# A change to a kernel

A Trainium2 kernel in raw Bass. Each change is traced through the code before it is run; then its result is given, and at the end why.

## The inputs

The reference program's inputs, by name, type and shape:

~~~text
L0_attn_a_x: float32 [4, 1024, 128]
L0_attn_a_Wk: float32 [128, 128]
L0_attn_a_Wq: float32 [128, 128]
L0_attn_a_Wv: float32 [128, 128]
L0_attn_a_Wo: float32 [128, 128]
L0_attn_a_bo: float32 [128]
L0_attn_a_kln_w: float32 [8]
L0_attn_a_kln_b: float32 [8]
L0_attn_a_qln_w: float32 [8]
L0_attn_a_qln_b: float32 [8]
L0_attn_b_ternary_factor_u: float32 [1024, 128]
L0_attn_b_ternary_factor_v: float32 [1024, 128]
L0_ffn_ln1_g: float32 [128]
L0_ffn_ln1_b: float32 [128]
L0_ffn_attn_w: float32 [128, 128]
L0_ffn_ln2_g: float32 [128]
L0_ffn_ln2_b: float32 [128]
L0_ffn_gate_w: float32 [8, 128]
L0_ffn_gate_proj: float32 [8, 512, 128]
L0_ffn_up_proj: float32 [8, 512, 128]
L0_ffn_down_proj: float32 [8, 128, 512]
~~~

## The kernel

This version passes the check below. Parts that the changes do not touch are left out, as marked.

~~~python
from contextlib import ExitStack
import concourse.bass as bass
from concourse import mybir
F32 = mybir.dt.float32
F32R = mybir.dt.float32r
BF16 = mybir.dt.bfloat16
U32 = mybir.dt.uint32
I32 = mybir.dt.int32
ALU = mybir.AluOpType
ACT = mybir.ActivationFunctionType
AX = mybir.AxisListType
P = 128
BATCH, SEQ, DIM = 4, 1024, 128
TILES = SEQ // P
ALL = BATCH * TILES
HALF = 512
EPS = 1e-5
HEADS, HD = 16, 8
GROUP = 4
GROUPS = HEADS // GROUP
STACK = P // GROUP
# ... lines 22 to 25 left out
BLOCKS = INTER // P
# ... lines 27 to 49 left out
    def __init__(self, eng, sem, base=0):
        self.eng, self.sem, self.base, self.n = eng, sem, base, 0
# ... lines 52 to 55 left out
def row_moments(dve, link, stats, mean, spread, work, tiles, spread_twice=None):
# ... lines 57 to 59 left out
    link(dve.scalar_tensor_tensor(out=work, in0=work, scalar=0.25, in1=work, op0=ALU.mult, op1=ALU.mult))
    link(dve.tensor_tensor(spread, stats[:, 0:tiles, 2], stats[:, 0:tiles, 5], ALU.add))
    link(dve.scalar_tensor_tensor(out=spread, in0=spread, scalar=1.0 / DIM, in1=work, op0=ALU.mult, op1=ALU.add))
# ... lines 63 to 74 left out
def half_deviations(act, k, a):
    _, plain, twice = half_columns(a)
# ... lines 77 to 87 left out
def clear_semaphores(nc, sems, drained=True):
    with nc.Block(no_gpsimd_drain=not drained) as block:
        @block.gpsimd
        def _(pool):
# ... lines 92 to 98 left out
def setup_phase(nc, d, k):
    with ExitStack() as ctx, ExitStack() as phase:
        def sb(name, shape, dt=F32):
            return ctx.enter_context(nc.sbuf_tensor(name, shape, dt))
        sems = []
        def sem(name):
            sems.append(ctx.enter_context(nc.semaphore(name)))
            return sems[-1]
# ... lines 107 to 132 left out
        def _(sp):
# ... lines 134 to 150 left out
        def _(act):
# ... lines 152 to 162 left out
            act.copy(constant_row[:, P - 1:P], k["ln_cols"][:, 1:2]).then_inc(row_done, 1)
            act.wait_ge(gates_full, 1)
            act.copy(gained_w[:, DIM + EXPERTS:], gate_ps[:, 0:EXPERTS])
            act.copy(k["gate_bias"][:, :], gate_ps[:, EXPERTS:2 * EXPERTS]).then_inc(gates_done, 1)
            act.wait_ge(folded_full, 1)
            act.copy(plain_w[:, DIM:DIM + EXPERTS], gate_ps[:, 2 * EXPERTS:3 * EXPERTS]).then_inc(folded_done, 1)
# ... lines 169 to 171 left out
            act.copy(k["head_w"][:, :], weight_ps[:, 0:HEAD_COLS]).then_inc(copied, 1)
        @block.gpsimd
        def _(pool):
# ... lines 175 to 202 left out
        def _(dve):
# ... lines 204 to 235 left out
        def _(pe):
# ... lines 237 to 260 left out
        clear_semaphores(nc, sems)
def attention_phase(nc, d, k):
    RINGS = 6
    HALVES_OF = 2
# ... lines 265 to 271 stand in the diff
    ROUTE = EARLY * EXPERTS
    COLS = GTOK * DIM
    STEPS = ((0, 3), (3, 6), (6, 9), (9, 12), (12, 14), (14, 16))
    STEP_TILES = 3
    HEAD_STAGES, EARLY_UNITS = 5, 12
    MASKED_OUTS = 2
    with ExitStack() as ctx, ExitStack() as phase:
        def sb(name, shape, dt=F32):
            return ctx.enter_context(nc.sbuf_tensor(name, shape, dt))
        sems = []
        def sem(name):
            sems.append(ctx.enter_context(nc.semaphore(name)))
            return sems[-1]
# ... lines 285 to 295 left out
        v1, q_st, k_st = k["v1"], k["q_st"], k["k_st"]
# ... lines 297 to 299 left out
        oT = sb("a_oT", [P, SEQ])
# ... lines 301 to 330 left out
        o_acc = ctx.enter_context(nc.psum_tensor("a_o_acc", [P, SEQ], F32))
# ... lines 332 to 337 left out
        half_stats, half_var, half_dev, half_scaled = (sem(n) for n in ("a_half_stats", "a_half_var", "a_half_dev", "a_half_scaled"))
        plain_part, plain_done, early_summed, rows_kept, head_normed, head_taken, head_stats = (
            sem(n) for n in ("a_plain_part", "a_plain_done", "a_early_summed", "a_rows_kept", "a_head_normed", "a_head_taken", "a_head_stats"))
# ... lines 341 to 347 stand in the diff
        SCORE_PIECES = (((0, 0, HALF),), ((1, P, HALF),), ((0, HALF, SEQ),), ((1, HALF, SEQ),), ((2, 2 * P, HALF), (3, 3 * P, HALF)),
                        ((2, HALF, SEQ),), ((3, HALF, SEQ),), ((4, 4 * P, SEQ),), ((5, 5 * P, SEQ),), ((6, 6 * P, SEQ), (7, 7 * P, SEQ)))
        MAX_PIECES = (((0, 0, P), (1, 0, 2 * P)), ((2, 0, 3 * P),), ((3, 0, HALF),), ((4, 0, HALF),), ((5, 0, HALF),),
                      ((4, HALF, 5 * P), (5, HALF, 6 * P)), ((6, 0, HALF),), ((6, HALF, 7 * P),), ((7, 0, HALF),), ((7, HALF, SEQ),))
        SCORES = [(pieces, h) for pieces in SCORE_PIECES for h in range(GROUP)]
        MAXES = [(pieces, (h + GROUP // 2) % GROUP) for pieces in MAX_PIECES for h in range(GROUP)]
        assert len(SCORES) == SCORE_UNITS and len(MAXES) == MAX_UNITS
        DIAGONALS = {3: (0,), 7: (1,), 19: (2, 3), 31: (4,), 35: (5,), 39: (6, 7)}
        FIRST_HIGH = 8
        LOW_KEYS_DONE = 27
        KEYS_FROM = (0, 20)
# ... lines 359 to 369 stand in the diff
                   (2, 28): ("count", 0), (2, 31): ("route_blocks", 0), (2, 35): ("route_firsts", 0), (3, 1): ("route_places", 0),
                   (4, 10): ("early_table", 0)}
        SENT_AT = [(3, i) for i in range(9, SCORE_UNITS, 2)] + [(4, i) for i in range(0, SCORE_UNITS, 2)]
        def early_steps(stage, i):
            if (stage, i) in ONCE_AT:
                yield ONCE_AT[stage, i]
            if stage == 0 and i in (10, 14, 18, 22):
                yield "plain_rows", (10, 14, 18, 22).index(i)
# ... lines 378 to 386 left out
        def sequence(g, prev, prep, follows, stage=None):
            two_ahead, first = prep or g < HALVES_OF, follows and not prev
            begin, end, made = 6 if first else 0, 37, 0
            for i in range(SCORE_UNITS):
                yield "score", i
                if prev and follows and i == 0:
                    yield "spread_high", 0
                if g == 1 and i == 0:
                    yield "stack_keys", 3
                    yield "stack_queries", 3
                if first and i in (1, 3):
                    for n in range(HALVES_OF):
# ... lines 399 to 411 stand in the diff
                    upto = -(-MAX_UNITS * (i - begin + 1) // (end - begin + 1))
                    for n in range(made, upto):
                        yield "max", n
                        if n == MAXES_LOW - 1:
                            yield "shift", 0
# ... lines 417 to 438 stand in the diff
                if prep and g in (3, 0) and prev and i == 12:
                    for what in ("stack_keys", "stack_queries"):
                        yield what, (g + 2) % GROUPS
                if prev and g == 0 and 32 <= i <= 36:
                    yield ("add_x", 0) if i == 32 else ("out_stats", i - 33)
                if follows and i == 21:
                    yield "turn_low", 0
                if stage is not None:
                    yield from early_steps(stage, i)
        def stage_of(b, g):
            G = GROUPS * b + g - (GROUPS * BATCH - HEAD_STAGES)
# ... lines 450 to 457 left out
        class Units:
# ... lines 459 to 467 left out
            def wait_full(self, eng):
                eng.wait_ge(unit_full, self.b * UNITS_BATCH + self.n + 1)
            def wait_filled(self, eng, n):
                eng.wait_ge(unit_full, self.b * UNITS_BATCH + n + 1)
            def wait_emptied(self, eng, n):
                eng.wait_ge(unit_free[n % RINGS], self.b * (UNITS_BATCH // RINGS) + n // RINGS + 1)
# ... lines 474 to 478 left out
        def half_of(tile, n):
            return tile[:, n * HALF:(n + 1) * HALF]
        @block.sync
        def _(sp):
# ... lines 483 to 490 left out
            def spread(G, half):
# ... lines 492 to 494 left out
                for h in range(GROUP):
                    rows = head_rows(h)
                    sp.dma_start(k_apart[G % 2][rows, h, cols].bitcast(F32), kT[0][rows, cols].bitcast(F32)).then_inc(k_spread[half], 16)
            def group(u, b, g, prev, prep, follows, high=None, stage=None):
                G, keys, free = GROUPS * b + g, {}, {}
                for what, n in sequence(g, prev, prep, follows, stage):
                    if what in ("score", "keys", "queries", "next_keys", "next_queries", "max", "turn_low", "turn_high", "turn_out", "turn_tokens",
                                "project_out", "turn_z", "project", "head_turn", "head_product", "count"):
                        u.next()
                    if what == "score":
                        free[n] = u.n
                    elif what in ("keys", "next_keys"):
                        keys[n] = u.n
                        if what == "next_keys":
                            u.wait_emptied(sp, u.n)
                            spread(G + 1, n)
                    elif what == "spread_low":
                        u.wait_filled(sp, free[LOW_KEYS_DONE])
                        u.wait_emptied(sp, keys[0])
                        spread(G + 2, 0)
                    elif what == "spread_high":
                        u.wait_filled(sp, high[0])
                        u.wait_emptied(sp, high[1])
                        spread(G + 1, 1)
                return free[SCORE_UNITS - 1], keys.get(1)
            u = Units(0, 0)
            u.n += 3 + TILES + 2
            for half in range(HALVES_OF):
                u.wait_emptied(sp, u.n - 1 + half)
# ... lines 524 to 526 left out
            high = group(u, 0, 0, False, False, True)
            clear_sent("f2")
            for b in range(BATCH - 1):
                u = Units(b, UNITS_BEFORE)
                for g in (1, 2, 3):
                    high = group(u, b, g, True, True, True, high, stage_of(b, g))
                high = group(u, b + 1, 0, True, True, True, high, stage_of(b + 1, 0))
                high = [n - UNITS_BATCH for n in high]
            u = Units(BATCH - 1, UNITS_BEFORE + EARLY_UNITS)
            for g in (1, 2, 3):
                high = group(u, BATCH - 1, g, True, False, g < GROUPS - 1, high, stage_of(BATCH - 1, g))
            sp.wait_ge(rows_clear, 16 * 2 * len(CLEARED))
        @block.tensor
        def _(pe):
            def turn_tiles(u, src, tiles, *made):
# ... lines 542 to 545 left out
                mm.then_inc(unit_full, 1)
# ... lines 547 to 555 left out
            def project(u, t, z_made=()):
                out = u.next()
                u.wait_empty(pe, *z_made)
                pe.matmul(out[:, 0:3 * DIM], zT[:, t * P:(t + 1) * P], k["w_qkv"][:, :], start=True, stop=True).then_inc(unit_full, 1)
            def turn_keys(u, nb, g, n):
                pe.wait_ge(stack_ready, GROUPS * nb + g + 1)
                return turn_tiles(u, heads_of(k_st, g), tiles_of(n))
            def turn_queries(u, nb, g, n):
                pe.wait_ge(queries_ready, GROUPS * nb + g + 1)
                return turn_tiles(u, heads_of(q_st, g), tiles_of(n))
            def maxima_unit(u, G, n, stacks=()):
                pieces, h = MAXES[n]
                out, col = u.next(), 0
                u.wait_empty(pe, *stacks)
                if n in KEYS_FROM:
                    pe.wait_ge(k_spread[KEYS_FROM.index(n)], 16 * GROUP * (G + 1))
                for qt, k0, k1 in pieces:
                    mm = pe.matmul(out[:, col:col + k1 - k0], qT[G % 2][:, qt * P:(qt + 1) * P], k_apart[G % 2][:, h, k0:k1], start=True, stop=True)
                    col += k1 - k0
                mm.then_inc(unit_full, 1)
            def turn_shifted(u, G, g, n):
                pe.wait_ge(shift_ready, HALVES_OF * G + n + 1)
                return turn_tiles(u, heads_of(q_st, g), tiles_of(n))
            def scores(u, G, n, shifted=()):
                pieces, h = SCORES[n]
                out, col = u.next(), 0
                u.wait_empty(pe, *shifted)
                for j, q0, q1 in pieces:
# ... lines 584 to 611 stand in the diff
            def project_out(u, n, turned):
                out = u.next()
                u.wait_empty(pe, turned)
                for i, t in enumerate(tiles_of(n)):
                    mm = pe.matmul(out[:, i * P:(i + 1) * P], o_tokT[:, t * P:(t + 1) * P], k["w_o"][:, :], start=True, stop=True)
                mm.then_inc(unit_full, 1)
# ... lines 618 to 620 left out
            def head_product(u, i, turned):
                out = u.next()
                u.wait_empty(pe, turned)
# ... lines 624 to 626 left out
                mm.then_inc(unit_full, 1)
            def count(u):
                out = u.next()
                u.wait_empty(pe)
                pe.wait_ge(chosen_ready, 1)
                flat = chosen.rearrange("p t e -> p (t e)")
# ... lines 633 to 647 stand in the diff
                        next_stacks.append(turn_queries(u, (G + 2) // GROUPS, (g + 2) % GROUPS, n))
                    elif what == "next_keys":
                        turn_keys(u, b, ahead, n)
# ... lines 651 to 668 stand in the diff
                        project_out(u, n, turned[n])
                    elif what == "turn_z":
                        z_made.append(turn_z(u, b + 1, tiles_of(n)))
                    elif what == "project":
                        project(u, n, z_made if n == 0 else ())
                    elif what == "head_turn":
                        head_turned = head_turn(u, n)
                    elif what == "head_product":
# ... lines 677 to 683 stand in the diff
                project(u, t, (z_made[t],) if t in z_made else ())
            for i in range(HALVES_OF):
                turn_keys(u, 0, 0, i)
            stacks = [turn_queries(u, 0, 0, i) for i in range(HALVES_OF)]
            for what, n in opening():
                if what == "max":
                    maxima_unit(u, 0, n, stacks if n == 0 else ())
# ... lines 691 to 710 stand in the diff
        @block.scalar
        def _(act):
            def token_dev(nb):
                act.wait_ge(var_ready, 2 * nb)
                act.activation(dev[:, :], spread[:, :], ACT.Sqrt).then_inc(dev_ready, 1)
            def first_head_dev():
                act.wait_ge(first_var, 1)
                act.activation(qk_dev[:, :, :, 0:GROUP], qk_var[:, :, :, 0:GROUP], ACT.Sqrt).then_inc(first_dev, 1)
# ... lines 719 to 721 left out
            def empty_z(u, tiles):
                src = u.next()
                u.wait_full(act)
                act.copy(zT[:, tiles[0] * P:(tiles[-1] + 1) * P], src[:, 0:len(tiles) * P]).then_inc(u.free(), 1)
            def projected(u, t):
# ... lines 727 to 729 left out
                act.copy(v_next[:, t, :, :].rearrange("p h s -> p (h s)"), src[:, 2 * DIM:3 * DIM]).then_inc(u.free(), 1)
                return u.n
            def values(u, made):
                for n in made:
                    u.wait_emptied(act, n)
                act.copy(v1[:, :, :, 0:HD], v_next[:, :, :, :]).then_inc(v_ready, 1)
            def empty(u, dst):
                src = u.next()
                u.wait_full(act)
                act.copy(dst, src[:, :]).then_inc(u.free(), 1)
            def weights(u, n):
                pieces, h = SCORES[n]
                src, width = u.next(), sum(q1 - q0 for _, q0, q1 in pieces)
                to, off = prob_of(*pieces[0][0:2])
# ... lines 744 to 752 stand in the diff
                for j, t in enumerate(range(*STEPS[i])):
                    ins = act.activation(head_norm[:, j * DIM:(j + 1) * DIM], k["x"][:, t * DIM:(t + 1) * DIM], ACT.Identity,
                                         bias=k["x_away"][:, t:t + 1], scale=k["x_rstd"][:, twice + t:twice + t + 1])
                ins.then_inc(head_normed, 1)
# ... lines 757 to 767 left out
            def group(u, b, g, prev, prep, follows, projects=()):
                G, ahead = GROUPS * b + g, (g + 1) % GROUPS
                for what, n in sequence(g, prev, prep, follows, stage_of(b, g)):
                    if what == "score":
                        weights(u, n)
# ... lines 773 to 780 stand in the diff
                    elif what == "turn_z":
                        empty_z(u, range(n * HALF_T, (n + 1) * HALF_T))
                    elif what == "project":
                        projects = (*projects, projected(u, n))
                    elif what == "keys":
                        empty(u, half_of(kT[0], n))
                    elif what == "queries":
                        empty(u, half_of(qT[g % 2], n))
                    elif what == "turn_high":
                        empty(u, half_of(qmT[g % 2], 1))
                    elif what in ("next_keys", "next_queries", "max", "turn_out", "project_out"):
                        u.next()
                    elif what == "token_dev":
                        token_dev(b + 1)
                    elif what == "head_dev":
                        head_dev(b + 1)
                    elif what == "half_dev":
                        act.wait_ge(half_var, 1)
                        half_deviations(act, k, 0).then_inc(half_dev, 1)
                    elif what == "head_rows":
                        head_rows(n)
                    elif what == "head_turn":
                        head_turned_rows(u, n)
                    elif what in ("head_product", "count"):
                        u.next()
                    elif what == "second_dev":
                        act.wait_ge(second_var, 1)
                        act.activation(rstd2, spread2, ACT.Sqrt).then_inc(second_dev, 1)
                    elif what == "keep_rows":
                        keep_rows(n)
                return projects
# ... lines 812 to 822 left out
            for n in range(HALVES_OF):
                empty(u, half_of(qmT[0], n))
            group(u, 0, 0, False, False, True)
            for b in range(BATCH - 1):
                u = Units(b, UNITS_BEFORE)
                made = group(u, b, 1, True, True, True)
                for g in (2, 3):
                    group(u, b, g, True, True, True)
                group(u, b + 1, 0, True, True, True, made[-RINGS:])
# ... lines 832 to 839 stand in the diff
        def _(pool):
            def square(nb, a, heads=slice(0, HEADS)):
                one = qk[:, :, a, heads, :]
                pool.tensor_tensor(qk_sq[:, a, :, heads, :], one, one, ALU.mult).then_inc(squares_ready, 1)
# ... lines 844 to 852 left out
            def stack_keys(nb, g):
# ... lines 854 to 857 left out
                pool.wait_ge(rounded, GROUPS * nb + g)
                pool.tensor_tensor(ks[:, :, :, 2 * HD:3 * HD].bitcast(F32R), key, ks[:, :, :, 0:HD], ALU.subtract)
                pool.tensor_copy(ks[:, :, :, HD:2 * HD], ks[:, :, :, 0:HD]).then_inc(stack_ready, 1)
            def stack_queries(nb, g):
# ... lines 862 to 866 left out
                pool.wait_ge(queries_rounded, GROUPS * nb + g)
                pool.tensor_tensor(qs[:, :, :, HD:2 * HD].bitcast(F32R), query, qs[:, :, :, 0:HD], ALU.subtract)
                pool.tensor_copy(qs[:, :, :, 2 * HD:3 * HD], qs[:, :, :, 0:HD]).then_inc(queries_ready, 1)
            def keep(u, G, j, made):
                u.wait_emptied(pool, made)
                pool.tensor_tensor(steps[:, j:j + 1], ones_column, ones_column, ALU.add)
                at, off = prob_of(j, j * P)
                mine = at[:, :, j * P - off:(j + 1) * P - off]
                pool.affine_select(out=mine, in_=mine, compare_op=ALU.is_ge, fill=0.0, base=0, pattern=[[0, GROUP], [1, P]],
                                   channel_multiplier=-1).then_inc(kept, 1)
# ... lines 877 to 900 left out
            def group(u, b, g, prev, prep, follows, projects=()):
                G = GROUPS * b + g
                for what, n in sequence(g, prev, prep, follows, stage_of(b, g)):
                    if what == "score":
                        u.next()
                        for j in DIAGONALS.get(n, ()):
                            keep(u, G, j, u.n)
                    elif what in ("keys", "queries", "next_keys", "next_queries", "max", "turn_low", "turn_high", "turn_out", "turn_tokens", "project_out", "turn_z",
                                  "head_turn", "head_product", "count"):
                        u.next()
                    elif what == "project":
                        u.next()
                        projects = (*projects, u.n)
                    elif what == "square":
                        if n:
                            for made in projects[-RINGS:]:
                                u.wait_emptied(pool, made)
                        square(b + 1, n)
                    elif what == "affine":
                        affine(b + 1, n)
                    elif what == "stack_keys":
                        stack_keys(b + 1 if g in (2, 3) else b, n)
                    elif what == "stack_queries":
                        stack_queries(b + 1 if g in (2, 3) else b, n)
                    elif what == "plain_rows":
                        plain_rows(n)
                    elif what == "add_rows":
                        add_rows(n)
                    elif what == "send":
                        send(u, n)
                return projects
# ... lines 932 to 956 left out
        def _(dve):
# ... lines 958 to 960 left out
            def token_stats(link, nb):
                if not (isinstance(nb, int) and nb == 0):
                    dve.wait_ge(x_in, 16 * (BATCH - 1))
# ... lines 964 to 1020 left out
            def maxima_unit(u, n, masked_by):
                pieces, h = MAXES[n]
                src, col = u.next(), 0
                u.wait_full(dve)
                masks = any(k1 == (qt + 1) * P for qt, _, k1 in pieces)
                if masks:
                    masked_by.append(u.n)
                    if len(masked_by) > MASKED_OUTS:
                        u.wait_emptied(dve, masked_by[-1 - MASKED_OUTS])
                for qt, k0, k1 in pieces:
                    width = k1 - k0
                    scores = src[:, col:col + width]
                    masked = masked_out[(len(masked_by) - 1) % MASKED_OUTS][:, col:col + width]
                    col += width
                    if k1 < (qt + 1) * P:
                        ins = dve.tensor_reduce(first_max[:, qt % HALF_T, h:h + 1], scores, AX.X, ALU.max)
                        continue
                    ins = dve.tensor_tensor_reduce(out=masked, in0=scores, in1=k["mask"][:, HALF - width:HALF], scale=1.0,
                                                   scalar=MASKED, op0=ALU.add, op1=ALU.max, accum_out=maxima[:, qt, h:h + 1])
                ins.then_inc(u.free(), 1)
                return u.n
            def shift(u, link, g, n, made):
                u.wait_emptied(dve, made)
                mine, heads = slice(n * HALF_T, (n + 1) * HALF_T), slice(g * GROUP, (g + 1) * GROUP)
                hi, lo = q_st[:, mine, heads, 3 * HD], q_st[:, mine, heads, 3 * HD + 1]
# ... lines 1046 to 1050 left out
            def normalise(u, link, g, n):
                src = u.next()
                u.wait_full(dve)
                mine = slice(n * HALF_T, (n + 1) * HALF_T)
                o = src[:, :].rearrange("p (t h s) -> p t h s", t=HALF_T, s=STACK)
                link(dve.reciprocal(o_den[:, mine, :], o[:, :, :, HD]))
                dve.tensor_tensor(o_tok[:, mine, g * GROUP:(g + 1) * GROUP, :], o[:, :, :, 0:HD],
                                  o_den[:, mine, :].unsqueeze(3).broadcast_to([P, HALF_T, GROUP, HD]), ALU.mult).then_inc(u.free(), 1)
            def add_out(u, link, b, n):
# ... lines 1060 to 1065 left out
                dve.tensor_tensor(proj[:, n * HALF_T:(n + 1) * HALF_T, :], o, bo, ALU.add).then_inc(u.free(), 1)
# ... lines 1067 to 1081 left out
            def half_sums(link):
                dve.wait_ge(affine_done, 2 * BATCH)
# ... lines 1084 to 1105 left out
            def second_moments(u, link, made):
# ... lines 1107 to 1110 left out
                _, plain, twice = half_columns(0)
# ... lines 1112 to 1190 left out
            def group(u, link, b, g, prev, prep, follows, masked_by, head_made=()):
                ahead, projected = (g + 1) % GROUPS, []
                for what, n in sequence(g, prev, prep, follows, stage_of(b, g)):
                    if what == "max":
                        made = maxima_unit(u, n, masked_by)
                    elif what == "next_keys":
                        dve.wait_ge(k_spread[n], 16 * GROUP)
                        keep_turned(u, half_of(kT[0], n))
                    elif what == "next_queries":
                        keep_turned(u, half_of(qT[ahead % 2], n))
# ... lines 1201 to 1207 stand in the diff
                        add_x(u, link, b - 1, projected)
                    elif what == "out_stats":
                        out_stats(b - 1, n)
                    elif what in ("score", "keys", "queries", "turn_low", "turn_high", "turn_tokens", "turn_z", "project"):
# ... lines 1212 to 1250 left out
            dve.memset(v1[:, :, :, HD:HD + 1], 1.0).then_inc(cleared, 1)
# ... lines 1252 to 1270 left out
            for b in range(BATCH - 1):
                link, u = Link(dve, link_sem, before), Units(b, UNITS_BEFORE)
                for g in (1, 2, 3):
                    made = group(u, link, b, g, True, True, True, masked_by, made)
                made = group(u, link, b + 1, 0, True, True, True, masked_by, made)
                masked_by = [n - UNITS_BATCH for n in masked_by]
                before += link.n
            b = BATCH - 1
            link, u = Link(dve, link_sem, before), Units(b, UNITS_BEFORE + EARLY_UNITS)
# ... lines 1280 to 1287 stand in the diff
        clear_semaphores(nc, sems)
def moe_phase(nc, d, k, name, first_time, out_dram=None):
    GROUPS_ALL = ALL // GTOK
    HALF_GROUPS = GROUPS_ALL // HALVES
# ... lines 1292 to 1294 left out
    RAWS = 12
# ... lines 1296 to 1304 left out
    with ExitStack() as ctx, ExitStack() as phase:
        def sb(n, shape, dt=F32):
            return ctx.enter_context(nc.sbuf_tensor(f"{name}_{n}", shape, dt))
        sems = []
        def sem(n):
            sems.append(ctx.enter_context(nc.semaphore(f"{name}_{n}")))
            return sems[-1]
        def pair(n):
            return [ctx.enter_context(nc.psum_tensor(f"{name}_{n}{i}", [P, HALF], F32)) for i in range(2)]
# ... lines 1314 to 1361 left out
            sem(n) for n in ("link", "stats_done", "var_ready", "dev_ready", "scale_ready"))
# ... lines 1363 to 1408 left out
        def _(sp):
# ... lines 1410 to 1414 left out
            for c in range(CHUNKS if first_time else 0):
                e, mat, _ = chunk(c)
# ... lines 1417 to 1477 left out
        def _(pe):
            def turn_weight(c):
# ... lines 1480 to 1484 left out
                turned = raw[c % RAWS].rearrange("p (q n) -> p n q" if chunk(c)[1] == 2 else "p (n q) -> p n q", n=BLOCKS)
# ... lines 1486 to 1599 left out
        def _(act):
            def normalise(g):
                a = g // HALF_GROUPS
                twice = half_columns(a)[2].start - a * HALF_TILES
                if g - GROUPS_BEFORE >= 2:
                    act.wait_ge(turn_full, g - GROUPS_BEFORE - 1)
                for t in range(GTOK):
                    at = g * GTOK + t
                    ins = act.activation(norm[g % 2][:, t * DIM:(t + 1) * DIM], k["x"][:, at * DIM:(at + 1) * DIM], ACT.Identity,
                                         bias=k["x_away"][:, at:at + 1], scale=k["x_rstd"][:, twice + at:twice + at + 1])
                ins.then_inc(norm_ready, 1)
# ... lines 1611 to 1618 left out
            def weight_high(c):
                _, mat, cols = chunk(c)
                act.wait_ge(weight_full, c + 1)
                if mat == 2:
                    act.copy(w_down[:, cols], out[c % 2][:, :]).then_inc(down_taken, 1)
                else:
                    act.copy(w_hi[mat][:, cols], out[c % 2][:, :]).then_inc(weight_hi, 1)
# ... lines 1626 to 1658 left out
            def high_rows(b):
# ... lines 1660 to 1662 left out
                act.copy(t_hi[b % TURNS][:, :], t32[b % TURNS][:, :]).then_inc(t_hi_ready, 1)
            def copy_turned(b):
# ... lines 1665 to 1668 left out
                act.copy(innerT[p][:, :], inner_turn[p][:, :]).then_inc(innerT_ready[p], 1)
# ... lines 1670 to 1686 left out
        def _(pool):
# ... lines 1688 to 1729 left out
        def _(dve):
# ... lines 1731 to 1795 left out
            def choose(a):
                mine = tiles(a)
                values, ours, others = logits[:, mine, :], pick[:, mine, :], other[:, mine, :]
# ... lines 1799 to 1812 left out
            def scan(a):
                _, tile_counts = tallies(a)
# ... lines 1815 to 1983 left out
def message_phase(nc, k):
# ... lines 1985 to 2001 left out
    with ExitStack() as ctx, ExitStack() as phase:
        def sb(n, shape, dt=F32):
            return ctx.enter_context(nc.sbuf_tensor(f"m_{n}", shape, dt))
        sems = []
        def sem(n):
            sems.append(ctx.enter_context(nc.semaphore(f"m_{n}")))
            return sems[-1]
        def ps(n, width):
            return ctx.enter_context(nc.psum_tensor(f"m_{n}", [P, width], F32))
# ... lines 2011 to 2020 left out
        turned = [sb(f"turned{g}", [P, 4, 4, 8, STACK]) for g in range(2)]
# ... lines 2022 to 2052 left out
            sem(n) for n in ("link", "var_ready", "dev_ready", "z_ready", "z_full", "zT_high", "zT_ready"))
# ... lines 2054 to 2115 left out
        def _(sp):
            for to, of in ((slice(0, RANK), slice(RANK, P)), (slice(RANK, P), slice(0, RANK))):
                sp.dma_start(swapped_uv[to, :], k["uv"][of, :]).then_inc(factors_swapped, 16)
            def swap(m, p):
# ... lines 2120 to 2122 left out
                sp.dma_start(dst[RANK:P, HALF:SEQ].bitcast(F32), src[0:RANK, HALF:SEQ].bitcast(F32)).then_inc(swapped[p], 16)
            def shuffle(n, g, first_move, moves):
                for move in range(first_move, moves):
                    i, j = divmod(move, 4)
                    sp.dma_start(sigT[g][j * STACK:(j + 1) * STACK, i, :, :, :],
                                 turned[g][i * STACK:(i + 1) * STACK, j, :, :, :]).then_inc(shuffled[g], 16)
            def shuffle_last():
                for a in range(2):
                    for i, j in LAST_MOVED[a]:
                        sp.dma_start(sigT[1][j * STACK:(j + 1) * STACK, i, :, :, :],
                                     turned[1][i * STACK:(i + 1) * STACK, j, :, :, :]).then_inc(last_moved[a], 16)
# ... lines 2134 to 2159 left out
        def _(pe):
# ... lines 2161 to 2276 left out
            def message(n, emptied):
# ... lines 2278 to 2282 left out
                for part, w, src in ((0, fin_lo, v1T_hi), (0, fin_hi, v1T_hi), (0, fin_hi, v1T_lo),
                                     (1, fin_lo, v2T_hi), (1, fin_hi, v2T_hi), (1, fin_hi, v2T_lo)):
                    for s in range(2):
                        rows = slice(s * RANK, (s + 1) * RANK)
                        last = part == 1 and src is v2T_lo
# ... lines 2288 to 2302 left out
            def body(b, c, n, p):
                turned, taken = turned_step(b, c), taken_step(b, c)
# ... lines 2305 to 2332 left out
                if turned is not None:
                    pe.wait_ge(head_normT_ready, turned + 1)
# ... lines 2335 to 2353 left out
        def _(act):
# ... lines 2355 to 2358 left out
            def high_z(b):
                for i in range(2):
                    act.wait_ge(z_full, 2 * b + i + 1)
                    act.copy(permuted(zT_hi[:, :], i), natural(unit[i][:, :])).then_inc(zT_high, 1)
            def empty_factors(m, p):
                if not first(m):
                    act.wait_ge(lo_ready, m)
                for i in range(2):
# ... lines 2367 to 2369 left out
                    act.copy(own_hi[p][:, cols], unit[i][:, :]).then_inc(uv_taken, 1)
            def empty_sources_tokens(m, p):
                act.wait_ge(tok_full, 2 * m + 2)
                act.copy(tok[p][:, 1, :, :].rearrange("p t r -> p (t r)"), unit[1][:, :]).then_inc(sources_tok_taken, 1)
            def swap_high(m, p):
                act.wait_ge(uv_taken, 2 * m + 2)
                act.copy(swap_hi[p][0:RANK, :], uv32[RANK:P, :])
                act.copy(swap_hi[p][RANK:P, HALF:SEQ], uv32[0:RANK, HALF:SEQ]).then_inc(high_swapped, 1)
# ... lines 2378 to 2400 left out
            def high_targets(n):
# ... lines 2402 to 2404 left out
                act.copy(v2T_hi[:, :], v2_ps[:, :]).then_inc(v2_high, 1)
            def high_sources(n, g):
                act.wait_ge(p1_done, 2 * n + g + 1)
                cols = slice(g * 2 * P, (g + 1) * 2 * P)
                act.copy(v1T_hi[:, cols], v1_ps[:, cols]).then_inc(v1_high, 1)
# ... lines 2410 to 2435 left out
            def body(b, c, n, p):
                turned = turned_step(b, c)
# ... lines 2438 to 2477 left out
        def _(pool):
# ... lines 2479 to 2532 left out
        def _(dve):
# ... lines 2534 to 2558 left out
            def normalise(b):
                if b == BATCH // HALVES:
                    scale(1)
                if b:
                    dve.wait_ge(z_full, 2 * b)
                means, rstds = (k["x_mean"], k["x_rstd"]) if b < BATCH // HALVES else (mean, rstd)
                for t in range(TILES):
                    n = b * TILES + t
                    ins = dve.tensor_scalar(z[:, t, :], k["x"][:, n * DIM:(n + 1) * DIM], means[:, n:n + 1], rstds[:, n:n + 1],
                                            ALU.subtract, ALU.mult)
                    if t % 4 == 3:
                        ins.then_inc(z_ready, 1)
# ... lines 2571 to 2582 left out
            def turn(n, j, s):
# ... lines 2584 to 2587 left out
                dve.transpose(turned[g][:, :, q, :, :], sig[j % 2][s][:, :].rearrange("p (t j a) -> p j t a", j=4, a=STACK)).then_inc(turn_ready, 1)
# ... lines 2589 to 2635 left out
            def second_moments():
                dve.wait_ge(head_stats, len(STEPS))
                row_moments(dve, link, k["stats"][:, 0:EARLY, :], mean2[:, :], spread2[:, :], k["x_work"][:, :], EARLY).then_inc(second_var, 1)
                _, plain, twice = half_columns(0)
# ... lines 2640 to 2655 left out
            def route_first():
                dve.wait_ge(z_full, 2 * BATCH)
# ... lines 2658 to 2873 left out
~~~

## The check

Each version is built for the chip and then run in the instruction-level simulator with its race detector on. The run must end, and the outputs must be finite and agree with the reference within bounds. A version can fail by a data race, a semaphore race, a deadlock, NaN or inf, wrong values, a read of memory that it has not written, or a refusal by the build. The simulator fills memory that was never written with NaN and refuses most reads of bytes that still belong to an earlier tile.

## Change 1, to the kernel above

~~~diff
--- before.py
+++ after.py
@@ -265,7 +265,7 @@
     HALF_T = TILES // HALVES_OF
     SCORE_UNITS, MAX_UNITS = 40, 40
     UNITS_AHEAD = 3 + TILES + 4 + MAX_UNITS + 2
-    UNITS_BEFORE = UNITS_AHEAD + SCORE_UNITS + MAX_UNITS + 4 + 1 + 4
+    UNITS_BEFORE = UNITS_AHEAD + SCORE_UNITS + MAX_UNITS + 4 + 1 + 4 + 1
     UNITS_BATCH = GROUPS * (SCORE_UNITS + MAX_UNITS + 4 + 2 + 2) + 2 + TILES + 2 + 2
     EARLY = ALL // HALVES
     EARLY_GROUPS = EARLY // GTOK
@@ -341,7 +341,7 @@
         second_var, second_dev, second_scaled, chosen_ready, places_ready = (
             sem(n) for n in ("a_second_var", "a_second_dev", "a_second_scaled", "a_chosen_ready", "a_places_ready"))
         queries_rounded, queries_ready = sem("a_queries_rounded"), sem("a_queries_ready")
-        unit_full, kept, weighed, o_free = (sem(n) for n in ("a_unit_full", "a_kept", "a_weighed", "a_o_free"))
+        unit_full, kept, weighed, o_free = sem("a_unit_full"), sem("a_kept"), *([sem(f"a_{n}_{half}") for half in ("low", "high")] for n in ("weighed", "o_free"))
         k_spread = [sem(f"a_k_spread_{half}") for half in ("low", "high")]
         unit_free = [sem(f"a_unit_free{i}") for i in range(RINGS)]
         block = phase.enter_context(nc.Block())
@@ -359,11 +359,12 @@
         MAXES_LOW = 12
         PROB_AT = {(0, 0): (0, 0), (0, 1): (0, 0), (1, 0): (1, 0), (1, 1): (1, 0), (2, 0): (0, 2 * P), (2, 1): (0, 0), (3, 0): (0, P),
                    (3, 1): (1, 0), (4, 1): (1, HALF), (5, 1): (0, P), (6, 1): (1, 2 * P), (7, 1): (1, P)}
-        WEIGHED_AFTER = {15: (0,), 20: (1,), 27: (2,), 32: (3,), 36: (4,), 39: (5,)}
-        WEIGHED_LATE = (6, 7)
+        WEIGHED_AFTER = {6: (0, 0), 11: (1, 0), 14: (0, 1), 18: (1, 1), 22: (2, 0), 24: (3, 0), 26: (2, 1), 31: (3, 1), 35: (4, 1)}
+        WEIGHED_LATE = {0: (5, 1), 2: (6, 1), 4: (7, 1)}
         def prob_of(j, q0):
             buffer, off = PROB_AT[j, q0 // HALF]
             return prob[buffer], off
+        PROJECTED_AT = (17, 19, 21, 23, 25, 27, 30, 32)
         HEAD_AT = {(0, 12): 0, (0, 20): 1, (0, 28): 2, (1, 4): 3, (1, 13): 4, (1, 22): 5}
         ONCE_AT = {(0, 0): ("half_moments", 0), (0, 5): ("half_dev", 0), (0, 8): ("half_scales", 0), (1, 33): ("second_moments", 0),
                    (2, 2): ("second_dev", 0), (2, 6): ("second_scales", 0), (2, 12): ("route_first", 0), (2, 19): ("route_second", 0),
@@ -399,13 +400,14 @@
                         yield ("next_keys", "next_queries")[i // 2], n
                 if prev and i == 3:
                     yield "turn_high", 0
-                if prev and i == 5:
-                    for n in WEIGHED_LATE:
-                        yield "weigh", n
-                if prev and i == 9:
+                if prev and i in WEIGHED_LATE:
+                    yield "weigh", WEIGHED_LATE[i]
+                if prev and i == 8:
+                    yield "empty_out", 1
+                if i == 27:
                     yield "empty_out", 0
-                if two_ahead and i in (24, 31, 33, 35):
-                    yield ("keys", "queries")[i // 33], (24, 31, 33, 35).index(i) % HALVES_OF
+                if two_ahead and i in (16, 29, 33, 37):
+                    yield ("keys", "queries")[i in (29, 37)], (16, 29, 33, 37).index(i) // 2
                 if two_ahead and i == LOW_KEYS_DONE + 1:
                     yield "spread_low", 0
                 if follows and begin <= i <= end:
@@ -417,22 +419,21 @@
                     made = upto
                     if i == end:
                         yield "shift", 1
-                for n in WEIGHED_AFTER.get(i, ()):
-                    yield "weigh", n
-                if prev and i == 17:
-                    for n in range(HALVES_OF):
-                        yield "turn_out", n
-                if prev and g == 0 and i in (23, 29):
-                    for n in range(HALVES_OF):
-                        yield ("turn_tokens", "project_out")[i == 29], n
+                if i in WEIGHED_AFTER:
+                    yield "weigh", WEIGHED_AFTER[i]
+                if prev and i == 10:
+                    yield "turn_out", 1
+                if i == 30:
+                    yield "turn_out", 0
+                if prev and g == 0 and i in (17, 19, 23, 25):
+                    yield ("turn_tokens", "project_out")[i // 23], (17, 19, 23, 25).index(i) % HALVES_OF
                 if prep and g == 1:
                     if i in (1, 3, 5):
                         yield ("token_stats", "token_dev", "token_norm")[i // 2], 0
                     if i in (13, 15):
                         yield "turn_z", i // 15
-                    if i in (21, 23, 26, 29):
-                        for n in range(2):
-                            yield "project", 2 * (21, 23, 26, 29).index(i) + n
+                    if i in PROJECTED_AT:
+                        yield "project", PROJECTED_AT.index(i)
                 if prep and g == 2 and i in (0, 2, 5, 7, 9, 10, 12, 20, 21):
                     yield {0: ("square", 1), 2: ("square", 0), 5: ("square_sums", 0), 7: ("head_dev", 0), 9: ("head_rstd", 0),
                            10: ("affine", 1), 12: ("stack_keys", 0), 20: ("affine", 0), 21: ("stack_queries", 0)}[i]
@@ -584,28 +585,26 @@
                     mm = pe.matmul(out[:, col:col + q1 - q0], k_apart[G % 2][:, h, j * P:(j + 1) * P], qmT[G % 2][:, q0:q1], start=True, stop=True)
                     col += q1 - q0
                 mm.then_inc(unit_full, 1)
-            def weigh(u, b, g, j, made):
+            def weigh(u, b, g, j, half, made):
                 G = GROUPS * b + g
                 u.wait_emptied(pe, made)
-                pe.wait_ge(kept, TILES * G + j + 1)
+                if j // HALF_T == half:
+                    pe.wait_ge(kept, TILES * G + j + 1)
                 if j == 0:
-                    if not (isinstance(G, int) and G == 0):
-                        pe.wait_ge(o_free, G)
-                    if g == 0:
+                    if G:
+                        pe.wait_ge(o_free[half], G)
+                    if g == 0 and half == 0:
                         pe.wait_ge(v_ready, b + 1)
-                lo = j * P
-                for q0, q1 in ((lo, max(lo, HALF)), (max(lo, HALF), SEQ)):
-                    if q0 == q1:
-                        continue
-                    weights_at, off = prob_of(j, q0)
-                    for h in range(GROUP):
-                        mm = pe.matmul(o_acc[h * STACK:(h + 1) * STACK, q0:q1], v1[:, j, g * GROUP + h, :],
-                                       weights_at[:, h, q0 - off:q1 - off], start=(j == 0),
-                                       stop=(j == (3 if q1 == HALF else TILES - 1)))
-                if j == TILES - 1:
-                    mm.then_inc(weighed, 1)
+                q0, q1 = max(j * P, half * HALF), (half + 1) * HALF
+                weights_at, off = prob_of(j, q0)
+                last = j == (half + 1) * HALF_T - 1
+                for h in range(GROUP):
+                    mm = pe.matmul(o_acc[h * STACK:(h + 1) * STACK, q0:q1], v1[:, j, g * GROUP + h, :],
+                                   weights_at[:, h, q0 - off:q1 - off], start=(j == 0), stop=last)
+                if last:
+                    mm.then_inc(weighed[half], 1)
             def turn_out(u, G, n):
-                pe.wait_ge(o_free, G + 1)
+                pe.wait_ge(o_free[n], G + 1)
                 return turn_tiles(u, lambda t: oT[:, t * P:(t + 1) * P], tiles_of(n))
             def turn_tokens(u, n, normed):
                 return turn_tiles(u, lambda t: o_tok[:, t, :, :].rearrange("p h s -> p (h s)"), tiles_of(n), normed)
@@ -633,15 +632,15 @@
                 pe.matmul(out[:, 0:ROUTE], k["below"][:, :], flat, start=True, stop=True)
                 pe.matmul(out[:, ROUTE:2 * ROUTE], k["ones"][:, :], flat, start=True, stop=True)
                 pe.matmul(out[:, 2 * ROUTE:2 * ROUTE + P], k["ones"][:, :], k["below"][:, :], start=True, stop=True).then_inc(unit_full, 1)
-            def group(u, b, g, prev, prep, follows, shifted, stacks, high=None):
+            def group(u, b, g, prev, prep, follows, shifted, stacks, late_made, normed, high=None):
                 G = GROUPS * b + g
-                ahead, last_of_prev = (g + 1) % GROUPS, u.n
-                score_made, next_stacks, z_made, normed, turned, shifted_high = {}, [], [], [], [], high
+                ahead, normed = (g + 1) % GROUPS, dict(normed)
+                score_made, next_stacks, z_made, turned, shifted_high = {}, [], [], [], high
                 for what, n in sequence(g, prev, prep, follows, stage_of(b, g)):
                     if what == "score":
                         scores(u, G, n, {0: (shifted,), FIRST_HIGH: (shifted_high,)}.get(n, ()))
-                        for piece in SCORES[n][0]:
-                            score_made[piece[0]] = u.n
+                        for j, q0, _ in SCORES[n][0]:
+                            score_made[j, q0 // HALF] = u.n
                     elif what == "keys":
                         turn_keys(u, (G + 2) // GROUPS, (g + 2) % GROUPS, n)
                     elif what == "queries":
@@ -651,18 +650,18 @@
                     elif what == "next_queries":
                         stacks = (*stacks, turn_queries(u, b, ahead, n))
                     elif what == "max":
-                        maxima_unit(u, G + 1, n, stacks if n == 0 else ())
+                        maxima_unit(u, G + 1, n, {0: stacks[0:1], MAXES_LOW: stacks[1:2]}.get(n, ()))
                     elif what == "turn_low":
                         shifted = turn_shifted(u, G + 1, ahead, 0)
                     elif what == "turn_high":
                         shifted_high = turn_shifted(u, G, g, 1)
                     elif what == "weigh":
-                        if n in WEIGHED_LATE:
-                            weigh(u, b - 1 if g == 0 else b, (g - 1) % GROUPS, n, last_of_prev)
+                        if n in WEIGHED_LATE.values():
+                            weigh(u, (G - 1) // GROUPS, (g - 1) % GROUPS, *n, late_made[n])
                         else:
-                            weigh(u, b, g, n, score_made[n])
+                            weigh(u, b, g, *n, score_made[n])
                     elif what == "turn_out":
-                        normed.append(turn_out(u, G - 1, n))
+                        normed[n] = turn_out(u, G - n, n)
                     elif what == "turn_tokens":
                         turned.append(turn_tokens(u, n, normed[n]))
                     elif what == "project_out":
@@ -677,7 +676,10 @@
                         head_product(u, n, head_turned)
                     elif what == "count":
                         count(u)
-                return shifted, next_stacks
+                return shifted, next_stacks, {piece: score_made[piece] for piece in WEIGHED_LATE.values()}, {0: normed[0]}
+            def before_batch(shifted, stacks, late_made, normed):
+                return (shifted - UNITS_BATCH, [n - UNITS_BATCH for n in stacks], {piece: n - UNITS_BATCH for piece, n in late_made.items()},
+                        {0: normed[0] - UNITS_BATCH})
             u = Units(0, 0)
             z_made = {tiles[0]: turn_z(u, 0, tiles) for tiles in OPENING_TILES}
             for t in range(TILES):
@@ -691,20 +693,20 @@
                 elif what == "turn_low":
                     shifted = turn_shifted(u, 0, 0, 0)
             high = turn_shifted(u, 0, 0, 1)
-            shifted, stacks = group(u, 0, 0, False, False, True, shifted, (), high)
+            state = group(u, 0, 0, False, False, True, shifted, (), {}, {}, high)
             for b in range(BATCH - 1):
                 u = Units(b, UNITS_BEFORE)
                 for g in (1, 2, 3):
-                    shifted, stacks = group(u, b, g, True, True, True, shifted, stacks)
-                shifted, stacks = group(u, b + 1, 0, True, True, True, shifted, stacks)
-                shifted, stacks = shifted - UNITS_BATCH, [n - UNITS_BATCH for n in stacks]
+                    state = group(u, b, g, True, True, True, *state)
+                state = before_batch(*group(u, b + 1, 0, True, True, True, *state))
                 assert u.n + 1 == UNITS_BEFORE + UNITS_BATCH + EARLY_UNITS * (b == BATCH - 2), u.n
             b, u = BATCH - 1, Units(BATCH - 1, UNITS_BEFORE + EARLY_UNITS)
             for g in (1, 2, 3):
-                shifted, stacks = group(u, b, g, True, False, g < GROUPS - 1, shifted, stacks)
-            for n in WEIGHED_LATE:
-                weigh(u, b, GROUPS - 1, n, u.n)
-            normed = [turn_out(u, GROUPS * BATCH - 1, n) for n in range(HALVES_OF)]
+                state = group(u, b, g, True, False, g < GROUPS - 1, *state)
+            _, _, late_made, normed = state
+            for piece in WEIGHED_LATE.values():
+                weigh(u, b, GROUPS - 1, *piece, late_made[piece])
+            normed[1] = turn_out(u, GROUPS * BATCH - 1, 1)
             turned = [turn_tokens(u, n, normed[n]) for n in range(HALVES_OF)]
             for n in range(HALVES_OF):
                 project_out(u, n, turned[n])
@@ -744,9 +746,9 @@
                 start = pieces[0][1] - off
                 u.wait_full(act)
                 act.activation(to[:, h, start:start + width], src[:, 0:width], ACT.Exp).then_inc(u.free(), 1)
-            def empty_out(G):
-                act.wait_ge(weighed, G + 1)
-                act.copy(oT[:, :], o_acc[:, :]).then_inc(o_free, 1)
+            def empty_out(G, half):
+                act.wait_ge(weighed[half], G + 1)
+                act.copy(half_of(oT, half), half_of(o_acc, half)).then_inc(o_free[half], 1)
             def head_rows(i):
                 act.wait_ge(half_scaled, 1)
                 twice = half_columns(0)[2].start
@@ -773,8 +775,8 @@
                     elif what == "turn_low":
                         empty(u, half_of(qmT[ahead % 2], 0))
                     elif what == "empty_out":
-                        empty_out(G - 1)
-                        if g == 0:
+                        empty_out(G - n, n)
+                        if g == 0 and n and prev:
                             values(u, projects)
                     elif what == "turn_tokens":
                         empty(u, half_of(o_tokT, n))
@@ -832,8 +834,8 @@
             b, u = BATCH - 1, Units(BATCH - 1, UNITS_BEFORE + EARLY_UNITS)
             for g in (1, 2, 3):
                 group(u, b, g, True, False, g < GROUPS - 1)
-            empty_out(GROUPS * BATCH - 1)
-            u.n += HALVES_OF
+            empty_out(GROUPS * BATCH - 1, 1)
+            u.n += 1
             for n in range(HALVES_OF):
                 empty(u, half_of(o_tokT, n))
         @block.gpsimd
@@ -1201,7 +1203,7 @@
                     elif what == "shift":
                         shift(u, link, ahead, n, made)
                     elif what == "turn_out":
-                        normalise(u, link, (g - 1) % GROUPS, n)
+                        normalise(u, link, (g - n) % GROUPS, n)
                     elif what == "project_out":
                         projected.append(add_out(u, link, b - 1, n))
                     elif what == "add_x":
@@ -1280,8 +1282,7 @@
             made = tuple(n - UNITS_BATCH for n in made)
             for g in (1, 2, 3):
                 made = group(u, link, b, g, True, False, g < GROUPS - 1, masked_by, made)
-            for n in range(HALVES_OF):
-                normalise(u, link, GROUPS - 1, n)
+            normalise(u, link, GROUPS - 1, 1)
             u.n += HALVES_OF
             add_x(u, link, b, [add_out(u, link, b, n) for n in range(HALVES_OF)])
         phase.close()
~~~

### Trace

1. The hunks in order.
 - `UNITS_BEFORE` gains 1.
 - `weighed` and `o_free` become pairs of semaphores (low, high).
 - `WEIGHED_AFTER` and `WEIGHED_LATE` now hold pieces `(j, half)` by score index; `PROJECTED_AT` is new.
 - `sequence` moves `weigh`, `empty_out`, `keys`/`queries`, `turn_out`, `turn_tokens`, `project_out` and `project`.
 - PE `weigh` handles one half per call on one half of `o_acc`; `turn_out` waits on `o_free[n]`.
 - PE `group` carries `late_made` and `normed`; `before_batch` rebases them; the tail is rewritten.
 - ACT `empty_out` copies one half of `o_acc` to `oT`; the `values` call gets the test `g == 0 and n and prev`; the tail does only half 1.
 - DVE `normalise` uses `(g - n) % GROUPS`; the tail does half 1.

2. Unit counts. The first group yields 40 scores, 40 maxima, 4 `next_*`, 4 `keys`/`queries`, 1 `turn_low`, and now one `turn_out` 0 at `i == 30`, which has no `prev` test: 90. `UNITS_AHEAD` = 3 + 8 + 4 + 40 + 2 = 57, so 147 is reached, and 57 + 40 + 40 + 4 + 1 + 4 + 1 = 147. A later group has 40 + 40 + 4 + `turn_high` + `turn_low` + 2 `turn_out` = 88, as in `UNITS_BATCH`. 4·88 + 14 = 366 = 61·6, so ring indices survive `n - UNITS_BATCH`. The tails drop one unit each on PE, ACT and DVE. Closed.

3. Are prob buffers overwritten before being weighed? ACT's `weights` waits only for its score unit, so the prior weigh must stand earlier on PE; the Trainium skill's TensorE page says matmuls complete in program order.
 - Scores 16–19 write buffer 0 columns 0–383 over (0,0), weighed at 6.
 - Scores 20–23 write buffer 0 from 512 over (0,1), weighed at 14.
 - Scores 24–27 write buffer 1 from 512 over (1,1), weighed at 18.
 - Scores 28–31 write buffer 1 columns 0–511 over (1,0), weighed at 11.
 - Scores 32–35 go over (2,1), weighed at 26; scores 36–39 over (3,1), weighed at 31.
 - In the next group, scores 0–3 follow 22 and 24, scores 4–7 follow 35, scores 8–11 follow late (5,1) at 0, and scores 12–15 follow late (6,1) and (7,1) at 2 and 4.
 All closed.

4. Are pieces weighed after being made and masked? (2,0) and (3,0) come from scores 16–19 and are weighed at 22 and 24; (4,1) from 28–31 at 35. `score_made[j, q0 // HALF]` keeps the last head's unit. Diagonal pieces have `j // HALF_T == half` and wait `kept`, whose order 0 to 7 is unchanged. Off-diagonal pieces hold no masked block, so they need no `kept`.

5. `o_acc` halves. [P, 1024] fp32 is 4 KiB per partition, two banks, one for each half if the tensor starts on a bank. Piece (0, half) has `start=True` over its whole 512 columns per 32-partition head. Low is finished at 24, copied by ACT at 27 while PE writes high; the next low write at 6 waits `o_free[0] >= G`. High finishes late at 4, is copied at 8, and (0,1) at 14 waits `o_free[1] >= G`. In `oT`, the low copy of group G follows PE's low transposes of G-1 through `weighed[0]`. Closed.

6. Who writes `v1` for a new batch, and when does PE need it? PE: `if g == 0 and half == 0: pe.wait_ge(v_ready, b + 1)`, in `weigh` of piece (0,0), which `WEIGHED_AFTER` puts at i = 6. ACT: `values` ends `.then_inc(v_ready, 1)` and in `group` is called only under `empty_out` with `if g == 0 and n and prev`. That is the yield `if prev and i == 8: yield "empty_out", 1`. So the wait stands at 6 and the increment at 8.

7. Does this cycle close? Trace the call `group(u, 1, 0, True, True, True, ...)`, G = 4, on both engines.
 - PE issues scores 0 to 6, with late weighs at 0, 2 and 4, so `weighed[1]` reaches 4.
 - After score 6 and the maxima of i = 6, PE takes `weigh (0, 0)`: `kept` is 33, `o_free[0]` is 4, both attainable. Then it waits `v_ready >= 2`.
 - ACT empties scores 0 to 6. At i = 7 it takes `weights(u, 7)`, whose `u.wait_full(act)` needs `unit_full` of score 7. PE issues that matmul only after the stalled weigh.
 - ACT therefore never gets to i = 8, where `values` would raise `v_ready` to 2.
 Neither can move. The old schedule had weigh 0 at 15 and `empty_out` at 9, so the increment came first; the new one reverses it.

8. Could `v_ready` already be 2? The opening's `values` call lies in the left-out lines 812 to 822. Batch 0's wait is for 1 and the count rises once per batch through `values`, whose `v1` copy is a single instruction. A second early increment would make the wait for batch b + 1 pass before its values are written, so in a passing kernel one opening increment is the consistent reading. No other printed increment of `v_ready` exists.

9. Does anything fail sooner, in groups 0 to 3 of batch 0? Group (0,0) waits `v_ready >= 1`, met by the opening. It has no late pieces and skips `o_free` since `if G`. `turn_out` 0 at 30 waits on `o_free[0]` from the copy at 27, after (3,0) at 24; ACT needs only scores up to 27, already issued. `turn_out` 1 at 10 follows the copy at 8.

10. Moved `keys`/`queries`: 16 gives keys 0, 29 queries 0, 33 keys 1, 37 queries 1. Keys 0 overwrites `kT[0]` low; its earlier reader, the previous `spread_low`, is awaited by PE's `k_spread[0]` at maximum 0, before 16. `spread_low` at 28 still follows. Stacks 0 and 1 are awaited at maxima 0 and 12, where query tiles 0 and 4 first matter. `turn_tokens` 0 at 17 precedes the overwriting `normalise` after 30. Closed.

11. Two added semaphores join `sems`. The tuple assignment unpacks to four names, and `group(..., *state)` matches the four returned items. No new operand reaches PSUM from Pool or DMA.

12. Ranking: the wait on `v_ready` at i = 6, served by an increment at i = 8 on an engine that needs score 7 first, blocks on every schedule at the first group of batch 1. Nothing earlier was found. The forecast is a hang.

Verdict before the run: it deadlocks (chance of passing: 4 in 100).

### Result

The version deadlocked.

~~~text
DeadlockException: Deadlock detected!
simulate(): machine quiescent with 40 timeline(s) still parked — deadlock:
  core 0 I-1900: parked on SemWait { wait: SyncWait { sync_type: semaphore, id: 172, ant_name: Some("a_v_ready"), wait_mode: sem_ge_imm, wait_value: Some(2), wait_reg: None }, receive_overhead_ns: 29 }
  core 0 I-344: parked on SemWait { wait: SyncWait { sync_type: semaphore, id: 196, ant_name: Some("a_unit_full"), wait_mode: sem_ge_imm, wait_value: Some(486), wait_reg: None }, receive_overhead_ns: 0 }
  core 0 I-5996: parked on SemWait { wait: SyncWait { sync_type: semaphore, id: 196, ant_name: Some("a_unit_full"), wait_mode: sem_ge_imm, wait_value: Some(438), wait_reg: None }, receive_overhead_ns: 8 }
[cut]
~~~

## Trying a fix

Steps 6 and 7 found it: I-1900 is PE's wait for `a_v_ready` 2; 438 is ACT's full wait for score 7 (421 + 16 + 1), and 486 is SP's for `free[LOW_KEYS_DONE]`. The message is cut. `values` must follow late piece (7, 1) at 4 and precede weigh (0, 0).

~~~diff
--- before.py
+++ after.py
@@ -403,5 +403,5 @@
                 if prev and i in WEIGHED_LATE:
                     yield "weigh", WEIGHED_LATE[i]
-                if prev and i == 8:
+                if prev and i == 6:
                     yield "empty_out", 1
                 if i == 27:
~~~

At 6, `empty_out` 1 needs only the late weighs issued by 4, and ACT raises `v_ready` before needing score 7, so PE passes weigh (0, 0). The wait on `weighed[1]` still protects the old `v1`, and `turn_out` 1 at 10 still follows. No unit count changes. The remaining risk is a second fault hidden behind the first, in the moved keys or projections or in the last batch, which the run never reached. Chance of passing: 86 in 100.

The patched version passed the check.

The pass confirms that moving `empty_out` 1 from i = 8 to 6 breaks the cycle and the check found no second fault behind it; the patched version was not run on a chip. The patch cures the fault. It gives up two scores of slack before ACT waits on `weighed[1]`. Moving key 6 of `WEIGHED_AFTER` to 8 is another place by the code, not run. The message names no engine; that 438 is ACT's wait and 486 is SP's follows from the unit count.

## Why change 1 failed

The rule comes from the code: between in-order streams, the increment must be reachable without any work that stands behind the wait for it. On a chip the same waits would be unsatisfiable, which the Trainium skill's hang page lists as a cause of hangs (not run).

The trace in hindsight. The forecast was right. Steps 6 and 7 decided it. The run also bears out step 8, whose single opening increment rested on left-out lines 812 to 822: `v_ready` had not reached 2. Step 5 rests on an unprinted assumption, that `o_acc` starts on a bank. The patched version keeps the two-half split, the unit counts, the prob placement and the moved `keys`/`queries` of steps 2 to 5 and 10, and the simulator accepted them there.

To carry over. When a software-pipelined schedule moves a step that waits on a semaphore, or the step that raises it, check that the engine that raises it can reach that step without any work that the waiting engine issues only after the wait.
